# A change to a kernel

A Trainium2 kernel in raw Bass. Each change is traced through the code before it is run; then its result is given, and at the end why.

## The inputs

From the reference program:

~~~python
kernel_name = 'mk_gnn_preln_d2_gnn_r8_b4b69a'
~~~

The reference program's inputs, by name, type and shape:

~~~text
x: float32 [12500, 128]
src: int32 [200000]
dst: int32 [200000]
edge_type_460: int32 [200000]
L0_gnn_Wn_w: float32 [128, 128]
L0_gnn_Wn_b: float32 [128]
L0_gnn_Wg_w: float32 [128, 128]
L0_gnn_Wg_b: float32 [128]
L0_gnn_Wa_w: float32 [128, 128]
L0_gnn_Wa_b: float32 [128]
L1_gnn_emb_rel: float32 [460, 128]
L1_gnn_attn_fc_w: float32 [128, 384]
L1_gnn_attn_fc2_w: float32 [1, 128]
L1_gnn_loop_weight: float32 [128, 128]
~~~

## The kernel

This version passes the check below. Parts that the changes do not touch are left out, as marked.

~~~python
from contextlib import ExitStack
import concourse.bass as bass
from concourse import mybir
F32 = mybir.dt.float32
BF16 = mybir.dt.bfloat16
I32 = mybir.dt.int32
ALU = mybir.AluOpType
ACT = mybir.ActivationFunctionType
AX = mybir.AxisListType.X
P = 128
NODES, D = 12500, 128
EDGES = 200000
RELS = 460
TILES = -(-NODES // P)
NODES_P = TILES * P
PAD_NODE = NODES_P - 1
# ... lines 17 to 21 left out
ALIGN = 2 * P
SEEN = (ITEMS - TILES + 1) * P
PG = 4
PGROUPS = -(-((SEEN + TILES * (ALIGN - 1)) // ALIGN) // PG // 2) * 2
PAIRS = PGROUPS * PG
SURE = SEEN // ALIGN
SPOTS = PAIRS * ALIGN
WIDE = D + 1
# ... lines 30 to 32 left out
GROUPS = TILES // G
# ... lines 34 to 43 left out
def wait(eng, sem, value):
    if isinstance(value, int) and value <= 0:
        return
    eng.wait_ge(sem, value)
def repeat(eng, count, step):
    step(0)
    with eng.Fori(1, count) as i:
        step(i)
class Core:
    def __init__(self, nc, ctx, clears=False):
        self.nc, self.ctx = nc, ctx
        self.cleared = [] if clears else None
        if clears:
            ctx.callback(nc.all_engine_barrier)
            ctx.callback(nc.clear_and_free_semaphores, self.cleared)
    def sb(self, name, shape, dt=F32):
        return self.ctx.enter_context(self.nc.sbuf_tensor(name, shape, dt))
    def ps(self, name, shape, dt=F32):
        return self.ctx.enter_context(self.nc.psum_tensor(name, shape, dt))
    def sem(self, name):
        if self.cleared is not None:
            self.cleared.append(self.nc.alloc_semaphore(name=name))
            return self.cleared[-1]
        return self.ctx.enter_context(self.nc.semaphore(name))
def group(ap, g):
    return ap[g] if isinstance(g, int) else ap[bass.ds(g, 1)].squeeze(0)
def load_numbers(nc, engine, ap, top):
    return nc.values_load_multi_w_load_instructions(
        ap, engines=(engine,), min_val=0, max_val=top,
        skip_runtime_bounds_check_because="the numbers are kept inside their bounds where they are made")[1]
def bc(ap, shape):
    return ap.to_broadcast(shape)
def stage_constants(nc, k):
    with ExitStack() as ctx:
        c = Core(nc, ctx)
        zeroed, made = c.sem("c_zeroed"), c.sem("c_made")
        ramp = c.sb("c_ramp", [P, P], I32)
        part = c.sb("c_part", [P, 1], I32)
# ... lines 82 to 87 stand in the diff
            pool.iota(part[:], [[1, 1]], base=0, channel_multiplier=1).then_inc(zeroed, 1)
            pool.wait_ge(zeroed, 4)
            pool.affine_select(out=k.ident[:], in_=k.ident[:], compare_op=ALU.not_equal, fill=1.0,
                               base=0, pattern=[[-1, P]], channel_multiplier=1).then_inc(made, 1)
            pool.affine_select(out=k.upper[:], in_=k.upper[:], compare_op=ALU.is_gt, fill=0.0,
                               base=0, pattern=[[1, P]], channel_multiplier=-1).then_inc(made, 1)
        @block.vector
        def _(dve):
            dve.memset(k.ones[:], 1.0)
            dve.memset(k.allb[:], 1.0)
            dve.wait_ge(zeroed, 4)
            dve.tensor_copy(k.iota[:], ramp[:])
            dve.tensor_copy(k.iota_p[:], part[:])
            dve.wait_ge(made, 2)
            dve.tensor_copy(k.identb[:], k.ident[:])
def stage_load(nc, k, src, dst, typ):
    with ExitStack() as ctx:
        c = Core(nc, ctx)
        runs, run = EDGES // 1600, 1600
        assert runs * run == EDGES and runs <= P
        flat = c.sb("l_flat", [runs, run], I32)
        follower = c.sb("l_follower", [P, 1], I32)
        falls = c.sb("l_falls", [P, run])
        fell = c.sb("l_fell", [P, 1])
        total = c.ps("l_total", [P, 512])
        ready, loaded, flat_in, fallen, counted = (
            c.sem("l_" + s) for s in ("ready", "loaded", "flat_in", "fallen", "counted"))
        block = ctx.enter_context(nc.Block())
        full = EDGES // (P * P)
        whole = EDGES // P - full * P
        rest = EDGES % P
        @block.sync
        def _(sp):
            sp.dma_start(flat[:], dst.rearrange("(p j) -> p j", j=run)).then_inc(flat_in, 16)
            sp.wait_ge(ready, 4)
            with nc.allow_non_contiguous_dma("124 single numbers"):
                sp.dma_start(follower[0:runs - 1, :], dst.rearrange("(p j) -> p j", j=run)[1:runs, 0:1]).then_inc(flat_in, 16)
            for n, a in enumerate((src, dst, typ)):
# ... lines 126 to 134 left out
        def _(dve):
            for n, pad in enumerate((PAD_NODE, PAD_NODE, 0)):
                dve.memset(k.raw[:, n, full, :], pad).then_inc(ready, 1)
            dve.memset(follower[:], NODES_P).then_inc(ready, 1)
# ... lines 139 to 151 left out
def stage_sort(nc, k):
    with ExitStack() as ctx:
# ... lines 154 to 172 left out
        for turn in range(2):
            with ExitStack() as inner:
                q = Core(nc, inner, clears=True)
                (rows_made, turned, taken, digits, hots, counted, link, ranked, placed, landed, loaded, read,
                 turns) = (q.sem(f"r{turn}_" + s) for s in (
# ... lines 178 to 225 left out
                    pe.wait_ge(rows_made, 1)
                    for m in range(3 * BLOCKS):
                        n, b = divmod(m, BLOCKS)
                        if m >= 2:
                            pe.wait_ge(taken, m - 1)
                        pe.transpose(psT[:, m % 2, 0:P], rowsf[:, n, b, :], k.ident[:]).then_inc(turned, 1)
                    pe.wait_ge(rows_made, 3)
                    def count(i):
                        pe.wait_ge(hots, i + 1)
                        wait(pe, link, i)
                        pe.matmul(psC[:, 0:P], onesb[:], hot[:], start=True, stop=True).then_inc(counted, 1)
                    repeat(pe, ROWS, count)
                    def send(i):
                        pe.wait_ge(hots, ROWS + i + 1)
                        pe.wait_ge(link, ROWS + 2 + SEND_LINKS * i)
                        pe.matmul(psC[:, 0:P], onesb[:], hot[:], start=True, stop=True)
                        pe.matmul(psR[:, 0:P], k.upper[:], hot[:], start=True, stop=True).then_inc(ranked, 1)
                    repeat(pe, ROWS, send)
                @block.scalar
                def _(act):
                    for m in range(3 * BLOCKS):
                        n, b = divmod(m, BLOCKS)
                        act.wait_ge(turned, m + 1)
                        act.copy(record[:, b * P:(b + 1) * P, n], psT[:, m % 2, 0:P]).then_inc(taken, 1)
                @block.gpsimd
                def _(pool):
                    def send(i):
                        pool.wait_ge(placed, i + 1)
                        pool.sem_inc(turns, 1)
                        pool.indirect_dma_start(d, bass.IndirectOffsetOnAxis(place[:, 0:1], 0), sent[:], None
                                                ).then_inc(landed, 16)
                        pool.wait_ge(landed, 16 * (i + 1))
                        pool.sem_inc(read, 1)
                    repeat(pool, ROWS, send)
                @block.sync
                def _(sp):
# ... lines 262 to 268 stand in the diff
        rows = c.sb("e_rows", [P, 3, BLOCKS, P])
        first = c.sb("e_first", [P, BLOCKS], I32)
        turn = c.sb("e_turn", [P, 3, BLOCKS, P])
        item = c.sb("e_item", [P, 2, BLOCKS, P])
        packed = c.sb("e_packed", [P, BLOCKS, P], I32)
        digit = c.sb("e_digit", [P, 2, BLOCKS, P], I32)
        highb = c.sb("e_highb", [P, 2, BLOCKS, P], BF16)
        mask = c.sb("e_mask", [P, BLOCKS, P])
        spare = c.sb("e_spare", [P, P])
        first_tile = c.sb("e_first_tile", [P, BLOCKS])
        below = c.sb("e_below", [P, TILES, BLOCKS])
        below2 = c.sb("e_below2", [P, BLOCKS, TILES])
        count = c.sb("e_count", [P, TILES])
        last = c.sb("e_last", [P, TILES])
        item_no_i = c.sb("e_item_no_i", [P, BLOCKS], I32)
        item_no = c.sb("e_item_no", [P, BLOCKS])
        tile_of = c.sb("e_tile", [P, BLOCKS])
        tile_node = c.sb("e_tile_node", [P, BLOCKS])
        tile_rows = c.sb("e_tile_rows", [BLOCKS, P], I32)
        chunk_of = c.sb("e_chunk_of", [P, BLOCKS], I32)
        totals = c.ps("e_totals", [P, 512])
        turned = c.ps("e_turned", [P, 6, 4, P])
        link, packs, dsts, stored, counts, totalled, tiled, chunked, numbered, gathered = (
            c.sem("e_" + n) for n in ("link", "packs", "dsts", "stored", "counts", "totalled", "tiled", "chunked",
                                      "numbered", "gathered"))
        highs, locals_, lows, srcs, turns, done, copied, kept, tiles_out, tiles_in = (
            c.sem("e_" + n) for n in ("highs", "locals", "lows", "srcs", "turns", "done", "copied", "kept", "tiles_out",
                                      "tiles_in"))
        block = ctx.enter_context(nc.Block())
        @block.sync
        def _(sp):
            sp.wait_ge(packs, 1)
            sp.dma_start(k.src_d.rearrange("(b p) f -> p b f", p=P), rows[:, 0]).then_inc(stored, 16)
            sp.wait_ge(dsts, 1)
            sp.dma_start(k.dst_d.rearrange("(b p) f -> p b f", p=P), rows[:, 1]).then_inc(stored, 16)
            sp.wait_ge(copied, 1)
# ... lines 305 to 314 left out
        def _(pool):
# ... lines 316 to 318 left out
            for b in range(BLOCKS):
                for n, d in enumerate((k.src_d, k.dst_d)):
# ... lines 321 to 324 left out
        def _(dve):
# ... lines 326 to 335 left out
            link_up(dve.tensor_tensor(below[:], bc(first_tile[:].unsqueeze(1), [P, TILES, BLOCKS]),
                                      bc(k.iota[:, 0:TILES].unsqueeze(2), [P, TILES, BLOCKS]), ALU.is_le))
# ... lines 338 to 343 left out
            link_up(dve.tensor_tensor(below2[:], bc(last[:].unsqueeze(1), [P, BLOCKS, TILES]),
                                      bc(item_no[:].unsqueeze(2), [P, BLOCKS, TILES]), ALU.is_le))
# ... lines 346 to 350 left out
            link_up(dve.tensor_scalar(spare[:], k.iota[:], float(NODES_P), None, ALU.add))
            dve.memset(k.place_col[:, ITEMS:], 0)
            dve.wait_ge(gathered, 16 * 2 * BLOCKS)
            link_up(dve.tensor_copy(packed[:], item[:, 0]))
            link_up(dve.tensor_tensor(turn[:, 2], item[:, 1], bc(tile_node[:].unsqueeze(2), [P, BLOCKS, P]),
                                      ALU.subtract))
            link_up(dve.tensor_scalar(digit[:, 0], packed[:], 18, None, ALU.arith_shift_right))
            dve.tensor_copy(highb[:, 0], digit[:, 0]).then_inc(highs, 1)
            dve.tensor_copy(highb[:, 1], turn[:, 2]).then_inc(locals_, 1)
            link_up(dve.tensor_scalar(digit[:, 1], packed[:], PACK - 1, None, ALU.bitwise_and))
            link_up(dve.tensor_copy(item[:, 0], digit[:, 1]))
            link_up(dve.tensor_scalar(mask[:], turn[:, 2], 0.0, None, ALU.is_ge))
            link_up(dve.scalar_tensor_tensor(mask[:], turn[:, 2], float(P), mask[:], ALU.is_lt, ALU.mult))
            wide = bc(spare[:].unsqueeze(1), [P, BLOCKS, P])
            link_up(dve.tensor_tensor(item[:, 0], item[:, 0], wide, ALU.subtract))
            link_up(dve.tensor_tensor(item[:, 0], item[:, 0], mask[:], ALU.mult))
            dve.tensor_tensor(turn[:, 1], item[:, 0], wide, ALU.add).then_inc(srcs, 1)
            link_up(dve.tensor_scalar(packed[:], packed[:], 14, None, ALU.arith_shift_right))
            link_up(dve.tensor_scalar(packed[:], packed[:], LOWS - 1, None, ALU.bitwise_and))
            dve.tensor_copy(turn[:, 0], packed[:]).then_inc(lows, 1)
            dve.wait_ge(done, 8)
            dve.tensor_scalar(k.place_col[:, 0:ITEMS], k.cols[:, 1], float(PAD_NODE), None, ALU.min)
        quads = [(f, b) for f in (2, 1, 0) for b in range(0, BLOCKS, 4)]
        @block.tensor
        def _(pe):
            pe.wait_ge(counts, 1)
            pe.matmul(totals[:, 0:TILES], k.ones[:], count[:], start=True, stop=True).then_inc(totalled, 1)
            pe.wait_ge(tiled, 1)
            pe.transpose(totals[0:BLOCKS, P:2 * P], tile_of[:], k.ident[:]).then_inc(totalled, 1)
            pe.wait_ge(locals_, 1)
            for q, (f, b0) in enumerate(quads):
                if f == 1:
                    pe.wait_ge(srcs, 1)
                if f == 0:
                    pe.wait_ge(lows, 1)
                if q >= 6:
                    pe.wait_ge(done, q - 5)
                for b in range(b0, min(b0 + 4, BLOCKS)):
                    mm = pe.transpose(turned[:, q % 6, b - b0, :], turn[:, f, b, :], k.ident[:])
# ... lines 390 to 395 stand in the diff
                act.wait_ge(turns, q + 1)
                m = min(4, BLOCKS - b0)
                place = k.dst_col if f == 2 else k.cols[:, f]
                act.copy(place[:, b0 * P:(b0 + m) * P], turned[:, q % 6, 0:m, :]).then_inc(done, 1)
def stage_buckets(nc, k):
    with ExitStack() as ctx:
        c = Core(nc, ctx, clears=True)
        number = c.sb("b_number", [P, ITEMS], I32)
        digit = c.sb("b_digit", [P, ITEMS], I32)
        hi = c.sb("b_hi", [P, ITEMS], BF16)
        lo = c.sb("b_lo", [P, ITEMS], BF16)
        M = SRC_HI * LANES
        CALLS = ITEMS // LANES
        marks = {}
        hi_hot = c.sb("b_hi_hot", [P, CALLS, SRC_HI, LANES], BF16)
        lo_hot = c.sb("b_lo_hot", [P, SRC_LO, ITEMS], BF16)
        part = c.sb("b_part", [P, 1], I32)
        part_hi_i = c.sb("b_part_hi_i", [P, 1], I32)
        part_lo_i = c.sb("b_part_lo_i", [P, 1], I32)
        part_hi = c.sb("b_part_hi", [P, 1])
        part_lo = c.sb("b_part_lo", [P, 1])
        same_lane = c.sb("b_same_lane", [P, LANES])
        same_hi = c.sb("b_same_hi", [P, SRC_HI])
        lanes = c.sb("b_lanes", [P, SRC_LO, LANES])
        lane_sum = c.sb("b_lane_sum", [P, SRC_LO])
        spread = c.sb("b_spread", [P, SRC_HI, SRC_LO])
        total = c.sb("b_total", [P, SRC_HI * SRC_LO])
        need_i = c.sb("b_need_i", [P, TILES], I32)
        need = c.sb("b_need", [P, TILES])
        upto = c.sb("b_upto", [P, TILES])
        PB = -(-PAIRS // P)
        pair_no_i = c.sb("b_pair_no_i", [P, PB], I32)
        pair_no = c.sb("b_pair_no", [P, PB])
        passed = c.sb("b_passed", [P, PB, TILES])
        pair_tile = c.sb("b_pair_tile", [P, PB])
        tile_rows = c.sb("b_tile_rows", [PB, P], I32)
# ... lines 432 to 434 left out
        link, hots, counted, summed, turned, copied, numbered, rows_out, rows_in = (
            c.sem("b_" + n) for n in ("link", "hots", "counted", "summed", "turned", "copied", "numbered", "rows_out",
# ... lines 437 to 443 left out
        def _(dve):
# ... lines 445 to 462 left out
            link_up(dve.tensor_scalar(k.skip[:], k.cols[:, 1], float(NODES_P), FAR, ALU.is_ge, ALU.mult))
# ... lines 464 to 473 left out
            link_up(dve.tensor_tensor(lanes[0:M], found, bc(same_lane[0:M].unsqueeze(1), [M, SRC_LO, LANES]), ALU.mult))
            link_up(dve.tensor_reduce(lane_sum[0:M], lanes[0:M], AX, ALU.add))
            link_up(dve.tensor_tensor(spread[0:M], bc(lane_sum[0:M].unsqueeze(1), [M, SRC_HI, SRC_LO]),
                                      bc(same_hi[0:M].unsqueeze(2), [M, SRC_HI, SRC_LO]), ALU.mult))
# ... lines 478 to 480 left out
            link_up(dve.tensor_scalar(need_i[:], total[:, 0:TILES], float(ALIGN - 1), None, ALU.add))
# ... lines 482 to 485 left out
            link_up(dve.tensor_scalar(k.base[:, 0], need[:], float(ALIGN), None, ALU.mult))
            link_up(dve.tensor_tensor(k.fill_at[:], k.base[0:1, 0], total[0:1, 0:TILES], ALU.add))
            link_up(dve.tensor_tensor(passed[:], bc(upto[:].unsqueeze(1), [P, PB, TILES]),
                                      bc(pair_no[:].unsqueeze(2), [P, PB, TILES]), ALU.is_le))
            link_up(dve.tensor_reduce(pair_tile[:], passed[:], AX, ALU.add))
            link_up(dve.tensor_scalar(pair_tile[:], pair_tile[:], float(TILES - 1), None, ALU.min))
            marks["spread"], marks["tile"] = spread_done, n[0]
        @block.tensor
        def _(pe):
            pe.wait_ge(hots, SRC_HI + SRC_LO)
            for j in range(CALLS):
                at = slice(j * LANES, (j + 1) * LANES)
                mm = pe.matmul(ps[0:M, 0:SRC_LO * LANES], hi_hot[:, j].rearrange("p h c -> p (h c)"), lo_hot[:, :, at],
                               start=(j == 0), stop=(j == CALLS - 1))
            mm.then_inc(counted, 1)
            pe.wait_ge(link, marks["spread"])
            pe.matmul(ps_total[:, 0:SRC_HI * SRC_LO], k.ones[0:M], spread[0:M].rearrange("p h v -> p (h v)"),
                      start=True, stop=True).then_inc(summed, 1)
            pe.wait_ge(link, marks["tile"])
            pe.transpose(ps_tile[0:PB, 0:P], pair_tile[:], k.ident[:]).then_inc(turned, 1)
        @block.scalar
        def _(act):
            act.wait_ge(turned, 1)
            act.copy(tile_rows[:], ps_tile[0:PB, 0:P]).then_inc(copied, 1)
        @block.sync
        def _(sp):
            sp.wait_ge(copied, 1)
            sp.dma_start(k.pair_d.rearrange("(b p) -> b p", p=P), tile_rows[:]).then_inc(rows_out, 16)
            sp.wait_ge(rows_out, 16)
            sp.dma_start(k.pair_row[:], k.pair_d.rearrange("(a p) -> a p", a=1)).then_inc(rows_in, 16)
            sp.wait_ge(rows_in, 16)
def stage_nodes0(nc, k, x, w):
    with ExitStack() as ctx:
        c = Core(nc, ctx)
        weights = c.sb("n_weights", [P, 2, D])
        biases = c.sb("n_biases", [P, 3, D])
        sq = c.sb("n_sq", [P, 2, G, D])
        h = c.sb("n_h", [P, 2, G, D])
        hT = c.sb("n_hT", [P, 2, G, P])
        gate_in = c.sb("n_gate_in", [P, 2, G, D])
        pre = c.sb("n_pre", [P, 2, G, D])
# ... lines 527 to 536 stand in the diff
            c.sem("n_" + s) for s in ("link", "centred", "squared", "varied", "rooted", "scaled", "summed"))
        hs, turned, copies, mult, sigs, pres, us = (
            c.sem("n_" + s) for s in ("hs", "turned", "copies", "mult", "sigs", "pres", "us"))
        block = ctx.enter_context(nc.Block())
        prev = k.pre_d.rearrange("(g t p) d -> g p t d", p=P, t=G)
        def rows_of(g):
            return k.u[:, bass.ds(g * G, G), :]
        def of(n, g):
# ... lines 545 to 550 stand in the diff
                    g = 2 * i + s
                    wait(sp, x_in[s], 16 * i)
# ... lines 553 to 582 stand in the diff
                    g = 2 * i + s
                    pool.wait_ge(hs, g + 1)
                    pool.tensor_copy(rows_of(g), h[:, s]).then_inc(held, 1)
            repeat(pool, GROUPS // 2, hold)
        @block.vector
        def _(dve):
            dve.wait_ge(bias_in, 48)
            dve.tensor_tensor(biases[:, 1], biases[:, 1], biases[:, 2], ALU.add).then_inc(biased, 1)
            def centre(i):
                for s in range(2):
                    g = 2 * i + s
                    dve.wait_ge(x_in[s], 16 * (i + 1))
                    dve.tensor_reduce(of(0, g), rows_of(g), AX, ALU.add).then_inc(link, 1)
                    dve.wait_ge(link, 2 * g + 1)
                    dve.tensor_scalar(of(1, g), of(0, g), -1.0 / D, None, ALU.mult).then_inc(link, 1)
                    dve.wait_ge(link, 2 * g + 2)
                    dve.tensor_tensor(rows_of(g), rows_of(g), bc(of(1, g).unsqueeze(2), [P, G, D]), ALU.add).then_inc(centred, 1)
                    if not (isinstance(g, int) and g == 0):
                        spread(g - 1, 1 - s)
            def spread(g, s):
                dve.wait_ge(squared, g + 1)
                dve.sem_inc(noted, 1)
                dve.tensor_reduce(of(0, g), sq[:, s], AX, ALU.add).then_inc(varied, 1)
            repeat(dve, GROUPS // 2 - 1, centre)
            dve.wait_ge(tail_in, 16)
            centre(GROUPS // 2 - 1)
            spread(GROUPS - 1, 1)
            dve.wait_ge(varied, GROUPS)
            dve.tensor_scalar(sums[:, 1], sums[:, 0], 1.0 / D, EPS, ALU.mult, ALU.add).then_inc(varied, 1)
            dve.wait_ge(rooted, 1)
            dve.reciprocal(sums[:, 0], sums[:, 2]).then_inc(scaled, 1)
            dve.wait_ge(scaled, 1)
            def scale(g, s):
                wait(dve, turned, g - 1)
                wait(dve, held, g - 1)
                dve.scalar_tensor_tensor(h[:, s], rows_of(g), 0.0, bc(of(0, g).unsqueeze(2), [P, G, D]),
# ... lines 619 to 628 left out
            def add_biases(g, s, i):
                dve.wait_ge(mult, g + 1)
                wait(dve, us, g - 1)
                dve.tensor_tensor(gate_in[:, s], psM[:, 0:G, 0, :], bc(biases[:, 0].unsqueeze(1), [P, G, D]), ALU.add).then_inc(summed, 1)
                wait(dve, out[s], 16 * i)
                dve.tensor_tensor(pre[:, s], psM[:, 0:G, 1, :], bc(biases[:, 1].unsqueeze(1), [P, G, D]), ALU.add).then_inc(pres, 1)
            def gated(g, s):
                dve.wait_ge(sigs, g + 1)
                dve.wait_ge(held, g + 1)
                dve.tensor_tensor(rows_of(g), rows_of(g), gate_in[:, s], ALU.mult).then_inc(us, 1)
            dve.wait_ge(biased, 1)
            scale(0, 0)
            repeat(dve, GROUPS // 2 - 1, step)
            step(GROUPS // 2 - 1)
            add_biases(GROUPS - 1, 1, GROUPS // 2 - 1)
            gated(GROUPS - 2, 0)
            gated(GROUPS - 1, 1)
        @block.tensor
        def _(pe):
            pe.wait_ge(wts, 32)
            def turn(g, s):
                pe.wait_ge(hs, g + 1)
                wait(pe, copies, g - 1)
                for t in range(G):
                    mm = pe.transpose(psT[:, s, t, :], h[:, s, t, :], k.ident[:])
                mm.then_inc(turned, 1)
            def product(g, s):
                pe.wait_ge(copies, g + 1)
                wait(pe, pres, g)
                for t in range(G):
                    mm = pe.matmul(psM[:, t], hT[:, s, t, :], weights[:], start=True, stop=True)
                mm.then_inc(mult, 1)
            def step(i):
                for s in range(2):
                    g = 2 * i + s
                    turn(g, s)
                    if not (isinstance(g, int) and g == 0):
                        product(g - 1, 1 - s)
            repeat(pe, GROUPS // 2, step)
# ... lines 668 to 676 stand in the diff
                    act.wait_ge(centred, g + 1)
                    wait(act, varied, g - 1)
                    act.activation(sq[:, s], rows_of(g), ACT.Square).then_inc(squared, 1)
            repeat(act, GROUPS // 2, square)
            act.wait_ge(varied, GROUPS + 1)
            act.activation(sums[:, 2], sums[:, 1], ACT.Sqrt).then_inc(rooted, 1)
            def copy(g, s):
                act.wait_ge(turned, g + 1)
                wait(act, mult, g - 1)
                act.copy(hT[:, s], psT[:, s, 0:G]).then_inc(copies, 1)
            def gate(g, s):
                act.wait_ge(summed, g + 1)
                act.activation(gate_in[:, s], gate_in[:, s], ACT.Sigmoid).then_inc(sigs, 1)
                act.wait_ge(pres, g + 1)
                act.dma_start(group(prev, g), pre[:, s]).then_inc(out[s], 16)
            def step(i):
                copy(2 * i, 0)
                if not isinstance(i, int):
                    gate(2 * i - 1, 1)
                copy(2 * i + 1, 1)
# ... lines 697 to 703 stand in the diff
    with ExitStack() as ctx:
        c = Core(nc, ctx)
        RING = 4
        wide = c.sb("m_wide", [P, 2, W * P], BF16)
        member = c.sb("m_member", [P, 2, W, P])
        BOTH = TILES + LOWS
        hot = c.sb("m_hot", [P, 2, W, BOTH], BF16)
        chosen = c.sb("m_chosen", [P, W, BOTH])
        spot = c.sb("m_spot", [P, W])
        place = c.sb("m_place", [P, RING, W], I32)
        rows = c.sb("m_rows", [P, RING, W, WIDE])
        high = c.sb("m_high", [STACK, 2, W * P], BF16)
        pick = c.sb("m_pick", [STACK, 2, W * P], BF16)
        ps_rows = c.ps("m_ps_rows", [P, 2, W, D])
        ps_both = c.ps("m_ps_both", [P, 2, 512])
        both = ps_both[:, :, 0:W * BOTH].rearrange("p s (w t) -> p s w t", w=W)
        ps_count = c.ps("m_ps_count", [P, 512])
        wide_in = [c.sem("m_wide_in0"), c.sem("m_wide_in1")]
        members, hots, picks, ranked, read, spots, places, types, masked, summed, rowed, counted = (
            c.sem("m_" + s) for s in ("members", "hots", "picks", "ranked", "read", "spots", "places", "types", "masked",
                                      "summed", "rowed", "counted"))
        based = c.sem("m_based")
        landed = [c.sem(f"m_landed{r}") for r in range(RING)]
        turns = c.sem("m_turns")
        block = ctx.enter_context(nc.Block())
        GS = ITEMS // W
        LAST = GS - 1
        STEPS = GS // RING
        assert STEPS * W * RING == ITEMS
        dsts = k.item_dst_d.rearrange("(g t) e -> g (t e)", t=W)
        highs = k.item_high_d.rearrange("(g t) e -> g (t e)", t=W)
        def items(g):
            return bass.ds(g * W, W)
        @block.sync
        def _(sp):
            def step(i):
                for r in range(RING):
# ... lines 741 to 743 left out
                    sp.dma_start(wide[:, s], group(dsts, g).partition_broadcast(P)).then_inc(wide_in[s], 16)
                    sp.dma_start(high[:, s], group(highs, g).partition_broadcast(STACK)).then_inc(wide_in[s], 16)
            repeat(sp, STEPS, step)
        @block.vector
        def _(dve):
            def matrices(g, s, i):
# ... lines 750 to 753 left out
                dve.tensor_tensor(hot[:, s, :, 0:TILES], bc(k.iota[:, 0:TILES].unsqueeze(1), [P, W, TILES]),
                                  bc(k.src_tile[:, items(g)].unsqueeze(2), [P, W, TILES]), ALU.is_equal).then_inc(hots, 1)
                dve.tensor_tensor(hot[:, s, :, TILES:], bc(k.iota[:, 0:LOWS].unsqueeze(1), [P, W, LOWS]),
                                  bc(k.cols[:, 0, items(g)].unsqueeze(2), [P, W, LOWS]), ALU.is_equal).then_inc(hots, 1)
# ... lines 758 to 787 left out
        def _(pe):
# ... lines 789 to 794 left out
            def before(g, s):
                rank = both[:, s, :, 0:TILES]
                pe.matmul(rank, k.ident[:], bc(k.base[:, s].unsqueeze(1), [P, W, TILES]), start=True, stop=False)
                for t in range(W - 1):
                    pe.matmul(rank[:, t + 1:W], k.allb[:], bc(hot[:, s, t, 0:TILES].unsqueeze(1), [P, W - 1 - t, TILES]),
# ... lines 800 to 835 left out
        def _(pool):
            def step(i):
                for r in range(RING):
# ... lines 839 to 842 left out
                    for t in range(W):
                        pool.indirect_dma_start(k.table_d[:], bass.IndirectOffsetOnAxis(place[:, r, t:t + 1], 0),
# ... lines 845 to 849 left out
def stage_sums0(nc, k):
    with ExitStack() as ctx:
        c = Core(nc, ctx, clears=True)
        RING = 4
        rows = c.sb("a_rows", [P, RING, PG, 2 * WIDE])
        pick = c.sb("a_pick", [P, 2, 2 * PG, P])
        ps = c.ps("a_ps", [P, 2, PG, D])
        row_in = [c.sem(f"a_row_in{r}") for r in range(RING)]
        picks, summed, added, emptied = (c.sem("a_" + n) for n in ("picks", "summed", "added", "emptied"))
# ... lines 859 to 861 left out
        tv = k.table_d[0:SPOTS, :].rearrange("(g q p j) d -> g p q (j d)", q=PG, p=P, j=2)
# ... lines 863 to 877 left out
        def _(dve):
            dve.memset(k.rows[:], 0.0).then_inc(emptied, 1)
            def choose(g, r, i):
                dve.wait_ge(row_in[r], 16 * (i + 1))
                wait(dve, summed, PG * (g - 1))
                dve.tensor_tensor(pick[:, r % 2], bc(chunks[:, r, :, D].unsqueeze(2), [P, 2 * PG, P]),
                                  bc(k.iota[:].unsqueeze(1), [P, 2 * PG, P]), ALU.is_equal).then_inc(picks, 1)
# ... lines 885 to 895 left out
            dve.wait_ge(emptied, 1)
# ... lines 897 to 909 left out
def stage_weights1(nc, k, w):
    with ExitStack() as ctx:
# ... lines 912 to 924 left out
        loaded, prods, taken, zeroed = (c.sem("w_" + s) for s in ("loaded", "prods", "taken", "zeroed"))
        block = ctx.enter_context(nc.Block())
        @block.sync
        def _(sp):
# ... lines 929 to 932 left out
            sp.wait_ge(zeroed, 1)
# ... lines 934 to 937 left out
        def _(dve):
            dve.memset(emb[:, RELS // P, :], 0.0).then_inc(zeroed, 1)
# ... lines 940 to 990 left out
def stage_nodes1(nc, k):
    with ExitStack() as ctx:
# ... lines 993 to 1004 left out
        x_in = [c.sem("p_x_in0"), c.sem("p_x_in1")]
        turned, copied, mult, prepared, gates, x1s, link, centred, squared, varied = (
            c.sem("p_" + s) for s in ("turned", "copied", "mult", "prepared", "gates", "x1s", "link", "centred",
                                      "squared", "varied"))
        noted, rooted, hs, turned2, copied2, looped, basics, taken = (
            c.sem("p_" + s) for s in ("noted", "rooted", "hs", "turned2", "copied2", "looped", "basics", "taken"))
        h_out = [c.sem("p_h_out0"), c.sem("p_h_out1")]
        b_out = [c.sem("p_b_out0"), c.sem("p_b_out1")]
        block = ctx.enter_context(nc.Block())
        view = lambda d: d.rearrange("(g t p) d -> g p t d", p=P, t=G)
        xv, prev, hv, bv = view(k.x_d), view(k.pre_d), view(k.h1_d), view(k.basis_d)
        score_out = c.sem("p_score_out")
        PAIRS = GROUPS // 2
# ... lines 1018 to 1021 left out
        def wide(ap):
            return bc(ap.unsqueeze(2), [P, G, D])
        def in_pairs(eng, one, other):
# ... lines 1025 to 1030 left out
            repeat(eng, PAIRS, step)
            other(GROUPS - 1, 1, PAIRS - 1)
        @block.sync
        def _(sp):
            def rows(g, s):
                wait(sp, x1s, g - 1)
                sp.dma_start(pre[:, s], group(prev, g)).then_inc(x_in[s], 16)
                sp.dma_start(xg[:, s], group(xv, g)).then_inc(x_in[s], 16)
# ... lines 1039 to 1041 left out
            repeat(sp, PAIRS, step)
        @block.vector
        def _(dve):
            def prepare(g, s, i):
                dve.wait_ge(x_in[s], 32 * (i + 1))
# ... lines 1047 to 1060 left out
            def spread(g, s):
                dve.wait_ge(squared, g + 1)
                dve.sem_inc(noted, 1)
# ... lines 1064 to 1096 left out
            repeat(dve, PAIRS - 1, step)
            step(PAIRS - 1)
            finish(GROUPS - 1, 1, PAIRS - 1)
        @block.tensor
        def _(pe):
            def turn(g, s, i):
                wait(pe, copied, g)
# ... lines 1104 to 1106 left out
            def product(g, s, i):
                pe.wait_ge(copied, g + 1)
# ... lines 1109 to 1116 left out
            product(GROUPS - 1, (GROUPS - 1) % 2, PAIRS - 1)
# ... lines 1118 to 1132 left out
        def _(act):
            def copy(g, s, i):
                act.wait_ge(turned, g + 1)
                wait(act, mult, g - 1)
                act.copy(aT[:, s], psT[:, 0:G]).then_inc(copied, 1)
# ... lines 1138 to 1156 left out
            def store(g, s, i):
# ... lines 1158 to 1160 left out
                with nc.allow_non_contiguous_dma("a number beside each row"):
                    act.dma_start(group(hv, g)[:, :, D:D + 1], k.node_scores[:, 0, bass.ds(g * G, G)].unsqueeze(2)
                                  ).then_inc(score_out, 16)
            in_pairs(act, copy2, store)
            for s in range(2):
                act.wait_ge(h_out[s], 16 * PAIRS)
                act.wait_ge(b_out[s], 16 * PAIRS)
            act.wait_ge(score_out, 16 * GROUPS)
def stage_attention(nc, k):
    with ExitStack() as ctx:
# ... lines 1171 to 1211 left out
        ones, emptied, tiles_in, hot, turned0, copied0, spread0, link = (
            c.sem("g_" + n) for n in ("ones", "emptied", "tiles_in", "hot", "turned0", "copied0", "spread0", "link"))
        wide_in = [c.sem("g_wide_in0"), c.sem("g_wide_in1")]
        row_in = [c.sem(f"g_row_in{r}") for r in range(RING)]
        places, minds, others, parted, turned, tabled, spread, topped, ran, owned = (
            c.sem("g_" + n) for n in ("places", "minds", "others", "parted", "turned", "tabled", "spread", "topped", "ran",
                                      "owned"))
        expanded, dropped, shrunk, weighed, weights, negated, distances, members, summed, added = (
            c.sem("g_" + n) for n in ("expanded", "dropped", "shrunk", "weighed", "weights", "negated", "distances",
                                      "members", "summed", "added"))
        turns = c.sem("g_turns")
# ... lines 1223 to 1235 left out
        def _(sp):
            sp.dma_start(tile_i[:], k.tile_d.rearrange("(a p) -> a p", a=1).partition_broadcast(P)).then_inc(tiles_in, 16)
            def load(g, r, i):
                wait(sp, minds, g - 1)
                wait(sp, others, g - 1)
                sp.dma_start(wide[:, r % 2], group(dsts, g).partition_broadcast(P)).then_inc(wide_in[r % 2], 16)
# ... lines 1242 to 1254 left out
        def _(dve):
# ... lines 1256 to 1264 left out
            ready(dve.tensor_copy(pick[:], bc(pick_at[:, 0].unsqueeze(2), [3 * S, S, P])))
# ... lines 1266 to 1272 left out
            dve.memset(k.acc[:], 0.0).then_inc(emptied, 1)
# ... lines 1274 to 1282 left out
            dve.wait_ge(emptied, 1)
# ... lines 1284 to 1322 left out
            def weighs(g, r, i):
# ... lines 1324 to 1327 left out
                chain(g, 14, dve.tensor_tensor(score[:], edge[:, s, :, 0:2], bc(edge[:, s, :, 2:3], [P, S, 2]), ALU.add))
                chain(g, 15, dve.scalar_tensor_tensor(score[:], score[:], SLOPE, score[:], ALU.mult, ALU.max))
                wait(dve, weights, g - 1)
# ... lines 1331 to 1413 left out
        def _(act):
# ... lines 1415 to 1434 left out
            def exps(g, r, i):
# ... lines 1436 to 1438 left out
                act.activation(weight[:, s], weigh[:, s], ACT.Exp).then_inc(weights, 1)
                act.wait_ge(weights, g + 1)
# ... lines 1441 to 1470 left out
def stage_out(nc, k, out):
    with ExitStack() as ctx:
# ... lines 1473 to 1477 left out
        b_in = [c.sem("o_b_in0"), c.sem("o_b_in1")]
        r_out = [c.sem("o_r_out0"), c.sem("o_r_out1")]
        dens, means, sums = (c.sem("o_" + s) for s in ("dens", "means", "sums"))
# ... lines 1481 to 1484 left out
        left = NODES - (GROUPS - 1) * G * P
# ... lines 1486 to 1493 left out
        def _(dve):
# ... lines 1495 to 1498 left out
            for g in range(GROUPS):
# ... lines 1500 to 1502 left out
                dve.tensor_tensor(mean[:], k.acc[:, g * G:(g + 1) * G, 1:D + 1],
                                  bc(den[:, 1, g * G:(g + 1) * G].unsqueeze(2), [P, G, D]), ALU.mult).then_inc(means, 1)
                dve.wait_ge(means, g + 1)
                if g >= 2:
                    dve.wait_ge(r_out[g % 2], 16 * (g // 2))
                dve.tensor_tensor(res[:, g % 2], mean[:], basis[:, g % 2], ALU.add).then_inc(sums, 1)
        @block.scalar
        def _(act):
            for g in range(GROUPS - 1):
                act.wait_ge(sums, g + 1)
                act.dma_start(ov[g], res[:, g % 2]).then_inc(r_out[g % 2], 16)
            s = (GROUPS - 1) % 2
            act.wait_ge(sums, GROUPS)
            act.dma_start(tail[0:m * P, :].rearrange("(t p) d -> p t d", p=P), res[:, s, 0:m]).then_inc(r_out[s], 16)
            act.dma_start(tail[m * P:left, :], res[0:left - m * P, s, m]).then_inc(r_out[s], 16)
            act.wait_ge(r_out[0], 16 * 7 + (16 if s == 0 else 0))
            act.wait_ge(r_out[1], 16 * 7 + (16 if s == 1 else 0))
class Kept:
    pass
def build(nc, x, src, dst, typ, w, out):
    k = Kept()
    k.src_d = nc.dram_tensor("src_rows", [ROWS, P], F32).ap()
    k.dst_d = nc.dram_tensor("dst_rows", [ROWS, P], F32).ap()
    k.item_high_d = nc.dram_tensor("item_high", [ITEMS, P], BF16).ap()
    k.item_dst_d = nc.dram_tensor("item_dst", [ITEMS, P], BF16).ap()
    k.tile_d = nc.dram_tensor("item_tiles", [ITEMS], I32).ap()
    k.x_d = nc.dram_tensor("x_rows", [NODES_P, D], F32).ap()
    k.pre_d = nc.dram_tensor("pre_rows", [NODES_P, D], F32).ap()
    k.h1_d = nc.dram_tensor("h1_rows", [NODES_P, D + 1], F32).ap()
    k.basis_d = nc.dram_tensor("basis_rows", [NODES_P, D], F32).ap()
    k.table_d = nc.dram_tensor("message_rows", [SPOTS + ALIGN, WIDE], F32).ap()
    k.pair_d = nc.dram_tensor("pair_tiles", [-(-PAIRS // P) * P], I32).ap()
    with ExitStack() as ctx:
        c = Core(nc, ctx)
        k.ident = c.sb("ident", [P, P])
        k.upper = c.sb("upper", [P, P], BF16)
# ... lines 1539 to 1544 stand in the diff
        k.tile_row = c.sb("tile_row", [1, ITEMS], I32)
        k.place_col = c.sb("place_cols", [P, ITEMS + 2 * S], I32)
        k.z_type = c.sb("z_type", [P, ROWS])
        k.node_scores = c.sb("node_scores", [P, 2, TILES])
        k.type_table = c.sb("type_table", [STACK, LOWS], BF16)
        k.type_row = c.sb("type_row", [STACK, 1])
        k.w1 = c.sb("w1", [P, D + 2])
        k.wg = c.sb("wg", [P, D])
        k.base = c.sb("base", [P, 2, TILES])
        k.fill_at = c.sb("fill_at", [1, TILES], I32)
        k.pair_row = c.sb("pair_row", [1, -(-PAIRS // P) * P], I32)
        stage_constants(nc, k)
        with ExitStack() as inner:
            q = Core(nc, inner)
            k.cols = q.sb("cols", [P, 2, ITEMS])
            with ExitStack() as edges:
                e = Core(nc, edges)
                k.raw = e.sb("raw_edges", [P, 3, BLOCKS, P], I32)
                k.unsorted = e.sb("unsorted", [1, 1], I32)
                stage_load(nc, k, src, dst, typ)
# ... lines 1565 to 1571 stand in the diff
            k.skip = q.sb("skips", [P, ITEMS])
            stage_buckets(nc, k)
            k.u = q.sb("node_rows", [P, TILES, D])
            stage_nodes0(nc, k, x, w)
            stage_messages0(nc, k)
        with ExitStack() as inner:
            k.rows = Core(nc, inner).sb("sum_rows", [P, TILES, D])
            stage_sums0(nc, k)
            stage_nodes1(nc, k)
        k.acc = c.sb("acc", [P, TILES, D + 1])
        stage_attention(nc, k)
        stage_out(nc, k, out)
    return nc
_EDGE = ("src", "dst", "edge_type_460")
def kernel(**inputs):
    import numpy as _np
    import concourse.bacc as _bacc
    from concourse import mybir as _mybir
    from concourse.bass_utils import run_bass_kernel_spmd as _run
    nc = _bacc.Bacc("TRN2", target_bir_lowering=False, num_devices=1)
    arrays, args = {}, {}
    for name in inputs:
        a = _np.ascontiguousarray(inputs[name])
        arrays[f"in_{name}"] = a
        args[name] = nc.dram_tensor(f"in_{name}", a.shape, _mybir.dt.from_np(a.dtype), kind="ExternalInput").ap()
    out = nc.dram_tensor("out_rows", [NODES, D], F32, kind="ExternalOutput").ap()
    build(nc, args["x"], *(args[n] for n in _EDGE), args, out)
    r = _run(nc, [arrays], core_ids=[0])
    return r.results[0]["out_rows"]
~~~

## The check

Each version is built for the chip and then run in the instruction-level simulator with its race detector on. The run must end, and the outputs must be finite and agree with the reference within bounds. A version can fail by a data race, a semaphore race, a deadlock, NaN or inf, wrong values, a read of memory that it has not written, or a refusal by the build. The simulator fills memory that was never written with NaN and refuses most reads of bytes that still belong to an earlier tile. The race detector takes semaphore waits and drains, with what follows from them, as order. Queue order serves between TensorE's matmuls and transposes, except in the row-tile case below; on another engine it does not order a compute instruction's write after an earlier compute instruction's read, whatever the distance. It also counts as data races, when nothing orders them, two engines on one PSUM bank and 32-partition quadrant, reads included; two matmuls from different row tiles of one tiling mode into one bank and quadrant; and two Pool instructions in which different Q7 cores both read or both write the same 16 partitions, the cores being counted from each operand's start partition. A wait on an engine's compute instruction covers its earlier compute instructions. Most reads of SBUF or PSUM bytes last written under another tensor's name are refused, padding included.

## Change 1, to the kernel above

~~~diff
--- before.py
+++ after.py
@@ -82,6 +82,7 @@
         block = ctx.enter_context(nc.Block())
         @block.gpsimd
         def _(pool):
+            pool.memset(k.zero[:], 0.0).then_inc(k.zeroed, 1)
             pool.memset(k.ident[:], 0.0).then_inc(zeroed, 1)
             pool.memset(k.upper[:], 1.0).then_inc(zeroed, 1)
             pool.iota(ramp[:], [[1, P]], base=0, channel_multiplier=0).then_inc(zeroed, 1)
@@ -262,7 +263,7 @@
                     sp.wait_ge(read, ROWS)
                     sp.dma_start(again[:], d.rearrange("(b p f) w -> p b (f w)", p=P, f=P)).then_inc(loaded, 16)
                     sp.wait_ge(loaded, 16)
-def stage_edges(nc, k):
+def stage_edges(nc, k, x):
     with ExitStack() as ctx:
         c = Core(nc, ctx, clears=True)
         raw = k.raw
@@ -390,6 +391,11 @@
                 mm.then_inc(turns, 1)
         @block.scalar
         def _(act):
+            act.wait_ge(k.zeroed, 1)
+            act.dma_start(k.table_d[SURE * ALIGN:(PAIRS + 1) * ALIGN, :].rearrange("(t p j) d -> p t (j d)", p=P, j=2),
+                          bc(k.zero[:].unsqueeze(1), [P, PAIRS + 1 - SURE, 2 * WIDE])).then_inc(k.emptied, 16)
+            act.dma_start(k.x_d[NODES:NODES_P, :], k.zero[0:NODES_P - NODES, 0:D]).then_inc(k.x_copied, 16)
+            act.dma_start(k.x_d[0:NODES, :], x).then_inc(k.x_copied, 16)
             act.wait_ge(totalled, 2)
             act.copy(tile_rows[:], totals[0:BLOCKS, P:2 * P]).then_inc(copied, 1)
             for q, (f, b0) in enumerate(quads):
@@ -527,10 +533,9 @@
         sums = c.sb("n_sums", [P, 3, TILES])
         psT = c.ps("n_psT", [P, 2, 8, P])
         psM = c.ps("n_psM", [P, 8, 2, D])
-        zero = c.sb("n_zero", [P, 2 * WIDE])
         filled = c.sem("n_filled")
-        held, noted, copied, wts, zeroed, tables, tail_in, bias_in, biased = (
-            c.sem("n_" + s) for s in ("held", "noted", "copied", "wts", "zeroed", "tables", "tail_in", "bias_in", "biased"))
+        held, noted, wts, zeroed, tail_in, bias_in, biased = (
+            c.sem("n_" + s) for s in ("held", "noted", "wts", "zeroed", "tail_in", "bias_in", "biased"))
         out = [c.sem("n_out0"), c.sem("n_out1")]
         x_in = [c.sem("n_x_in0"), c.sem("n_x_in1")]
         link, centred, squared, varied, rooted, scaled, summed = (
@@ -545,6 +550,10 @@
             return sums[:, n, bass.ds(g * G, G)]
         @block.sync
         def _(sp):
+            for n, name in enumerate(("L0_gnn_Wa_w", "L0_gnn_Wn_w")):
+                sp.dma_start(weights[:, n, :], w[name]).then_inc(wts, 16)
+            for n, name in enumerate(("L0_gnn_Wa_b", "L0_gnn_Wn_b", "L0_gnn_Wg_b")):
+                sp.dma_start(biases[:, n, :], w[name].partition_broadcast(P)).then_inc(bias_in, 16)
             xv = x[0:(GROUPS - 1) * G * P, :].rearrange("(g t p) d -> g p t d", p=P, t=G)
             def step(i):
                 for s in range(2):
@@ -553,30 +562,25 @@
                     sp.dma_start(rows_of(g), group(xv, g)).then_inc(x_in[s], 16)
             repeat(sp, GROUPS // 2 - 1, step)
             g = GROUPS - 2
+            for s in range(2):
+                sp.wait_ge(x_in[s], 16 * (GROUPS // 2 - 1))
             sp.dma_start(rows_of(g), xv[g]).then_inc(x_in[0], 16)
-            sp.wait_ge(zeroed, 2)
+            sp.wait_ge(zeroed, 1)
             at = (GROUPS - 1) * G * P
             whole = (NODES - at) // P
             sp.dma_start(k.u[:, (GROUPS - 1) * G:(GROUPS - 1) * G + whole, :],
                          x[at:at + whole * P, :].rearrange("(t p) d -> p t d", p=P)).then_inc(x_in[1], 16)
             sp.dma_start(k.u[0:NODES - at - whole * P, TILES - 1, :], x[at + whole * P:NODES, :]).then_inc(tail_in, 16)
-            for n, name in enumerate(("L0_gnn_Wa_w", "L0_gnn_Wn_w")):
-                sp.dma_start(weights[:, n, :], w[name]).then_inc(wts, 16)
-            for n, name in enumerate(("L0_gnn_Wa_b", "L0_gnn_Wn_b", "L0_gnn_Wg_b")):
-                sp.dma_start(biases[:, n, :], w[name].partition_broadcast(P)).then_inc(bias_in, 16)
-            sp.wait_ge(tables, 16)
+            sp.wait_ge(k.emptied, 16)
             for a in range(0, TILES, 14):
                 ends = load_numbers(nc, mybir.EngineType.SP, k.fill_at[0:1, a:a + 14], SPOTS)
                 for end in ends:
                     sp.dma_start(k.table_d[bass.ds(end, ALIGN), :].rearrange("(p j) d -> p (j d)", j=2),
-                                 zero[:, 0:2 * WIDE]).then_inc(filled, 16)
-            sp.dma_start(k.x_d[0:NODES, :], x).then_inc(copied, 16)
-            sp.dma_start(k.x_d[NODES:NODES_P, :], zero[0:NODES_P - NODES, 0:D]).then_inc(copied, 16)
-            sp.wait_ge(copied, 32)
+                                 k.zero[:, 0:2 * WIDE]).then_inc(filled, 16)
+            sp.wait_ge(k.x_copied, 32)
             sp.wait_ge(filled, 16 * TILES)
         @block.gpsimd
         def _(pool):
-            pool.memset(zero[:], 0.0).then_inc(zeroed, 1)
             pool.memset(k.u[:, TILES - 1, :], 0.0).then_inc(zeroed, 1)
             def hold(i):
                 for s in range(2):
@@ -668,9 +672,6 @@
             product(GROUPS - 1, 1)
         @block.scalar
         def _(act):
-            act.wait_ge(zeroed, 1)
-            act.dma_start(k.table_d[SURE * ALIGN:(PAIRS + 1) * ALIGN, :].rearrange("(t p j) d -> p t (j d)", p=P, j=2),
-                          bc(zero[:].unsqueeze(1), [P, PAIRS + 1 - SURE, 2 * WIDE])).then_inc(tables, 16)
             def square(i):
                 for s in range(2):
                     g = 2 * i + s
@@ -697,7 +698,6 @@
                 gate(2 * i, 0)
             repeat(act, GROUPS // 2, step)
             gate(GROUPS - 1, 1)
-            act.wait_ge(tables, 16)
             for s in range(2):
                 act.wait_ge(out[s], 16 * (GROUPS // 2))
 def stage_messages0(nc, k):
@@ -1539,6 +1539,8 @@
         k.allb = c.sb("allb", [P, P], BF16)
         k.ones = c.sb("ones", [P, P])
         k.identb = c.sb("identb", [P, P], BF16)
+        k.zero = c.sb("zero", [P, 2 * WIDE])
+        k.zeroed, k.emptied, k.x_copied = (c.sem(n) for n in ("zeroed", "emptied", "x_copied"))
         k.iota = c.sb("iota", [P, P])
         k.iota_p = c.sb("iota_p", [P, 1])
         k.dst_col = c.sb("dst_cols", [P, ITEMS])
@@ -1565,7 +1567,7 @@
                 unsorted = nc.values_load(k.unsorted[:], min_val=0, max_val=1)
                 with nc.If(unsorted > 0):
                     stage_sort(nc, k)
-                stage_edges(nc, k)
+                stage_edges(nc, k, x)
             stage_weights1(nc, k, w)
             k.src_tile = q.sb("src_tiles", [P, ITEMS])
             k.src_low = q.sb("src_lows", [P, ITEMS])
~~~

### Trace

1. Hunks in order.
- stage_constants: a Pool memset of `k.zero`, incrementing `k.zeroed` by 1.
- stage_edges: new parameter `x`.
- stage_edges, scalar: wait on `k.zeroed`, then three DMAs. One zeroes the `k.table_d` tail (`k.emptied`), one zeroes the `k.x_d` padding, and one copies `x` (`k.x_copied`).
- stage_nodes0 names: `n_zero`, `copied` and `tables` go.
- stage_nodes0, sync: weight and bias loads move to the front, two waits on `x_in` are added, and `zeroed` goes from 2 to 1. `tables` becomes `k.emptied`, the x copy goes, and the wait becomes `k.x_copied` 32.
- stage_nodes0, gpsimd: one memset goes.
- stage_nodes0, scalar: the `zeroed` wait, the table DMA and the final `tables` wait go.
- build: `k.zero`, three semaphores, and the call with `x`.

2. Constants. TILES = ceil(12500/128) = 98 and NODES_P = 12544, so the padding is 44 rows. WIDE = 129, so `k.zero` is [128, 258] fp32, 1032 bytes per partition. PSUM psT in nodes0 is declared with 8 slots and the tail arithmetic uses G tiles; `rows_of` needs G to divide 98, and `psT[:, s, 0:G]` needs G at most 8, with GROUPS even. G = 7 and GROUPS = 14 fit.

3. Do the names exist when used? `k.zero` and the three semaphores are created after `k.identb`, ahead of `stage_constants(nc, k)`. `c` in build is a Core without clears, so they stay out of any `self.cleared` list. The semaphores of stage_edges that get cleared are only the `e_` ones. `x` is passed in `stage_edges(nc, k, x)`.

4. stage_constants. `zeroed` there still receives ident, upper, ramp and part: 4 increments, against `wait_ge(zeroed, 4)`. The new memset uses a different semaphore, `k.zeroed`, so the count of 4 holds. It writes bytes that no neighbouring Pool instruction touches. SBUF is legal for GpSimd.

5. First read of `k.zero`. The scalar engine runs `act.wait_ge(k.zeroed, 1)` before `bc(k.zero[:]...)`. The memset's own completion raises that semaphore, and it never falls. The whole [128, 258] is written under its own name. The second DMA reads `k.zero[0:44, 0:128]`, inside it. Both follow the wait.

6. Do the early DMAs collide in DRAM? `k.table_d` rows SURE*256 to (PAIRS+1)*256 end exactly at SPOTS + ALIGN, the tensor's end. `k.x_d` receives 0..12499 and 12500..12543, which are disjoint. In the printed lines, stage_edges itself moves `src_d`, `dst_d` and its own tiles, and stage_buckets writes `pair_d`; neither names `table_d` or `x_d`. The other table writers are the fills in nodes0 and the indirect writes in messages0. The sort's record tensor `d` is defined in left-out lines.

7. Can a fill overtake the zeroing? SP executes `sp.wait_ge(k.emptied, 16)` before the first `load_numbers`. Only one DMA increments `k.emptied`, so 16 means every part has landed; the Trainium skill's DMA page says only the full count does. The fills read `k.zero` too: memset, `k.zeroed`, table DMA, `k.emptied`, SP is a chain of waits, so that read is ordered as well.

8. The removed wait `act.wait_ge(tables, 16)` at the end of the scalar stream: what replaces it? SP, in the same block, has waited for `k.emptied` and ends on `filled` 16*98 and `k.x_copied` 32. messages0 follows in a new block. The table is therefore complete before nodes0 ends, as it was through `tables`. For `x_d`, two increments of 16 meet the single wait of 32, which only both full DMAs can reach. Its printed reader, `xv` in stage_nodes1, comes later.

9. DMAs in flight when stage_edges ends: is anything they use released? Sources are `k.zero`, held by the build-level stack, and the DRAM input `x`; destinations are DRAM; semaphores are build-level. The exit clears `e_` semaphores, which none of the three increments. Nothing reused lies under them.

10. `zeroed` in nodes0. The remaining increment is `pool.memset(k.u[:, TILES - 1, :], 0.0)`, 1 in all. SP waits for 1, where 2 would have hung. The scalar wait on it is gone, matching the moved DMA. The tail DMA fills rows 0..83 of tile 97 after that wait: at = 11648, 852 rows remain, whole = 6, and 84 are left. DVE waits `tail_in` 16, so the memset is covered through SP.

11. The added waits `sp.wait_ge(x_in[s], 16 * (GROUPS // 2 - 1))` ask for 96 each. `repeat(sp, 6, step)` issues i = 0..5 to each `x_in[s]`. At i = 0 the wait is dropped; at i = 3 it is 48; at i = 5 it is 80, and the DMA then takes it to 96. Only then do the seventh DMAs start, rows_of(12) on `x_in[0]` and the six tiles on `x_in[1]`, reaching 112. DVE's `centre(5)` waits for 96 and `centre(6)` for 112. No increment of the seventh load can help meet 96, so the change narrows a semaphore question. No engine must act for the DMAs to finish, so there is no cycle.

12. Moved weight loads. `weights` and `biases` are fresh tensors of this stage, with no earlier accessor in it. Two DMAs give `wts` 32, which PE awaits; three give `bias_in` 48, which DVE awaits before the bias addition. DVE no longer depends on SP reaching late waits: SP issues all five before any wait, so no deadlock arises.

13. Leftover names. Visible nodes0 code uses `copies`, not `copied`, and no visible line uses `tables` or local `zero`. Ten lines of the DVE part are left out (619 to 628), so nothing is asserted of them.

14. Operand legality on the scalar queue. Plain fp32 copies suit HWDGE. The broadcast is on the source, which may repeat. The x copy has 12500 rows of 512 bytes, in all under 65,535. The table transfer has 1032-byte runs, unchanged in shape and on the same queue.

15. Space. 1032 bytes per partition become permanent, replacing the same amount in nodes0; full totals cannot be formed from the printed lines. Visible large tensors (`acc` at 98*129*4 = 50,568 bytes, `node_rows` at 50,176) suggest room. The semaphore count rises by one overall.

16. Weighing. No printed access is unordered, unwritten or miscounted. The riskiest new access is the scalar table zeroing left in flight across stages, and `sp.wait_ge(k.emptied, 16)` closes it before the fills and messages. Residual doubt is in space and unseen lines. The forecast is a pass.

Verdict before the run: it passes the check (chance of passing: 88 in 100).

### Result

The version passed the check. It also gave the right result on a Trainium2 chip.

## Why change 1 passed

A near version failed with a semaphore race:

~~~text
SemaphoreRace: DVE (I-11430) waits for semaphore $124 n_x_in0 >= 96, which can be met by SP (I-1599) (incremented it to 96) and also by SP (I-1618) (incremented it to 112): on hardware the wait may pass after either.
~~~

From that version to this one:

~~~diff
--- before.py
+++ after.py
@@ -563,4 +563,6 @@
             repeat(sp, GROUPS // 2 - 1, step)
             g = GROUPS - 2
+            for s in range(2):
+                sp.wait_ge(x_in[s], 16 * (GROUPS // 2 - 1))
             sp.dma_start(rows_of(g), xv[g]).then_inc(x_in[0], 16)
             sp.wait_ge(zeroed, 1)
~~~

The place at risk is `x_in[0]`, which a loop of six loads raises to 96 and `sp.dma_start(rows_of(g), xv[g])` raises to 112. DVE's `centre(5)` waits for exactly 96.

Without the added `sp.wait_ge(x_in[s], 16 * (GROUPS // 2 - 1))`, SP last waited for 80 on that semaphore. The sixth and seventh loads could then both be in flight, and the near version's message says that the wait can be met by I-1599 (to 96) and by I-1618 (to 112). With the line, SP issues the seventh load only after the full 96. The same loop covers `x_in[1]`.

The deciding rule is in the message. The Trainium skill's DMA page gives the chip reason: two DMAs in flight on one semaphore can fill the count before the earlier data has landed.

The kernel before change 1 issued the same loads without this wait. What protected it is likely `dve.wait_ge(bias_in, 48)`: the bias loads were issued after the seventh load, so DVE began `centre` late. On the chip, strongly ordered increments make them land after each engine's earlier writes, since the bias loads and the `x_in` loads all use 16 engines. Change 1 moved the bias loads to the front and removed that delay. Keeping the old bias position together with the other edits was not run.

The trace in hindsight. The forecast was right, and step 11 decided it: SP reaches 96 before it issues the load to 112, and the near version's message shows the race that arises without that wait.

Step 16 looked for the risk in another place, with "The riskiest new access is the scalar table zeroing": the near version failed on `n_x_in0`. Step 12 goes too far in "DVE no longer depends on SP reaching late waits": only the bias wait lost that dependence, since the `tail_in` load and the loads to 112 still follow SP's waits. It did not tie the moved bias loads to the 96 wait.

Steps 6, 13 and 15 rested partly on left-out lines. The pass settles their doubts about space and other names for the checked run.

To carry over. When loads that an engine waits for first are moved ahead of other DMAs on the issuing queue, check every later wait on a shared DMA semaphore: the next DMA on it may be issued only after the awaited value is reached, unless another wait already protects it, as `dve.wait_ge(bias_in, 48)` likely did before change 1.
